# A change to a kernel

A Trainium2 kernel in Tile for eight cores. Each change is traced through the code before it is run; then its result is given, and at the end why.

## The inputs

From the reference program:

~~~python
kernel_name = 'mk_prb_d1_jaxref_r4_321df6'
_drawn_inputs = setup_float32
def setup_float32(seed: int=0):
    np.random.seed(seed)
    _w = jnp.asarray
    def _L0_attn_setup():
        import jax, jax.numpy as jnp
        import numpy as np
        NUM_HEADS = 16
        ROPE_BASE = 10000.0
        def _rotate_half(x):
            half = x.shape[-1] // 2
            x1, x2 = (x[..., :half], x[..., half:])
            return jnp.concatenate((-x2, x1), axis=-1)
        def _rope_cos_sin(seq_len, dim, dtype):
            inv_freq = 1.0 / ROPE_BASE ** (jnp.arange(0, dim, 2, dtype=jnp.float32) / dim)
            t = jnp.arange(seq_len, dtype=jnp.float32)
            freqs = jnp.einsum('i,j->ij', t, inv_freq)
            emb = jnp.concatenate((freqs, freqs), axis=-1)
            return (emb.astype(dtype), None)
        key = jax.random.key(0)
        k1, k2, k3 = jax.random.split(key, 3)
        B, S, D = (4, 256, 512)
        return {'hidden_states': jax.random.normal(k1, (B, S, D), dtype=jnp.float32), 'w_qkv': jax.random.normal(k2, (3 * D, D), dtype=jnp.float32) * 0.02, 'b_qkv': jax.random.normal(k3, (3 * D,), dtype=jnp.float32) * 0.02}
    _L0_attn_in = _L0_attn_setup()
    def _L0_ffn_setup():
        import jax, jax.numpy as jnp
        import numpy as np
        GROUP_SIZE = 64
        def ternary_quant(w_fp32, g=GROUP_SIZE):
            w = w_fp32.astype(jnp.bfloat16)
            w_g = w.reshape(-1, g)
            scale = jnp.clip(jnp.mean(jnp.abs(w_g), axis=-1, keepdims=True), 1e-08, None)
            q = jnp.clip(jnp.round(w_g / scale), -1, 1)
            w_hat = (q * scale).reshape(w.shape)
            return w + jax.lax.stop_gradient(w_hat - w)
        def rms_norm(x):
            eps = jnp.finfo(x.dtype).eps.astype(jnp.float32)
            xf = x.astype(jnp.float32)
            inv = jax.lax.rsqrt(jnp.mean(xf * xf, axis=-1, keepdims=True) + eps)
            return (xf * inv).astype(x.dtype)
        key = jax.random.key(0)
        k1, k2, k3 = jax.random.split(key, 3)
        B, S, D = (2, 512, 512)
        H = 4 * D
        x = jax.random.normal(k1, (B, S, D), dtype=jnp.float32).astype(jnp.bfloat16)
        w_gate_up = jax.random.normal(k2, (2 * H, D), dtype=jnp.float32) * 0.02
        w_proj = jax.random.normal(k3, (D, H), dtype=jnp.float32) * 0.02
        return {'x': x, 'w_gate_up': w_gate_up, 'w_proj': w_proj}
    _L0_ffn_in = _L0_ffn_setup()
    _d = {'L0_attn_hidden_states': _L0_attn_in['hidden_states'], 'L0_attn_w_qkv': _L0_attn_in['w_qkv'], 'L0_attn_b_qkv': _L0_attn_in['b_qkv'], 'L0_ffn_w_gate_up': _L0_ffn_in['w_gate_up'], 'L0_ffn_w_proj': _L0_ffn_in['w_proj']}
    _x0 = _d['L0_attn_hidden_states']
    _d['L0_attn_hidden_states'] = jax.random.normal(jax.random.fold_in(jax.random.key(0), 1), (1, 4096, 512), dtype=_x0.dtype)
    del _x0
    return _d
def setup_float32(seed=0):
    import zlib
    import numpy as np
    out = dict(_drawn_inputs(seed))
    spreads = {}
    factors = {'L0_attn_w_qkv': 2.983, 'L0_attn_b_qkv': 3.284}
    for name, (base, spread) in spreads.items():
        noise = np.random.default_rng([zlib.crc32(name.encode()), seed]).standard_normal(out[name].shape)
        drawn = base * np.exp(spread * noise) if base else spread * noise
        out[name] = jnp.asarray(drawn.astype(out[name].dtype))
    for name, factor in factors.items():
        out[name] = (out[name] * factor).astype(out[name].dtype)
    return out
def setup_inputs():
    return {k: jnp.asarray(v).astype(jnp.bfloat16) for k, v in setup_float32(0).items()}
~~~

## The kernel

This version passes the check below. Parts that the changes do not touch are left out, as marked.

~~~python
import math
import numpy as np
import concourse.bass as bass
from concourse import mybir
F32 = mybir.dt.float32
BF = mybir.dt.bfloat16
I32 = mybir.dt.int32
ALU = mybir.AluOpType
ACT = mybir.ActivationFunctionType
AX = mybir.AxisListType
ENG = mybir.EngineType
GROUPS = [list(range(8))]
EIGHT = ("core_a", "core_b", "hbm")
S, D, HD = 4096, 512, 32
SCALE = 1.0 / math.sqrt(HD)
TOP = 86.0
PAIR_LIMIT = (TOP / SCALE) ** 2 * 0.97
VS = 2.0 ** -20
L_LOW, L_HIGH, L_FLOOR = VS * math.exp(-50.0), VS * math.exp(TOP - 0.5), 1e-32
# ... lines 20 to 29 left out
def rope_tables():
    inv = 1.0 / 10000.0 ** (np.arange(0, HD, 2, dtype=np.float32) / HD)
    ang = np.arange(S, dtype=np.float32)[None, :] * inv.astype(np.float32)[:, None]
# ... lines 33 to 36 left out
def kernel(tc, ins, outs):
# ... lines 38 to 40 left out
    wqkv, bqkv = ins["L0_attn_w_qkv"], ins["L0_attn_b_qkv"]
    wgu_in, wp_in = ins["L0_ffn_w_gate_up"], ins["L0_ffn_w_proj"]
# ... lines 43 to 46 left out
    id_d = nc.inline_tensor(np.eye(128).astype(ml_dtypes.bfloat16), name="ident")
    bones_d = nc.inline_tensor(np.kron(np.eye(4), np.ones((32, 1))).astype(ml_dtypes.bfloat16), name="bones")
    PSUM = bass.MemoryType.PSUM
    with (
        tc.tile_pool(name="const", bufs=1) as cp,
        tc.tile_pool(name="work", bufs=2) as wk,
        tc.tile_pool(name="pp", bufs=6) as ppool,
        tc.tile_pool(name="psS", bufs=3, space=PSUM) as psS,
        tc.tile_pool(name="psV", bufs=1, space=PSUM) as psV,
        tc.tile_pool(name="psF", bufs=1, space=PSUM) as psF,
        tc.tile_pool(name="scratch", bufs=1, space=bass.MemoryType.DRAM) as dp,
    ):
        xT = [cp.tile([128, 8, 4, 128], BF, name=f"xT{i}") for i in range(4)]
        orecv = [xT[s // 2][:, 4 * (s % 2):4 * (s % 2) + 4].rearrange("p r k t -> p (r k t)").rearrange("p (r f) -> p r f", r=8)
                 for s in range(8)]
        wgu = cp.tile([128, 4, 8, 4, 128], BF, name="wgu")
        wp = cp.tile([128, 8, 2, 512], BF, name="wp")
        frecv = [cp.tile([128, 8, 64], BF, name=f"frecv{i}") for i in range(4)]
        fsend = [cp.tile([128, 8, 64], BF, name=f"fsend{i}") for i in range(4)]
        QK = cp.tile([128, S], BF, name="QK")
        KQ = cp.tile([128, S], BF, name="KQ")
        V = cp.tile([128, 32, 2, 33], BF, name="V")
        hT = cp.tile([128, 16, 512], BF, name="hT")
        xn, gu_raw, gu_q, guT = (hT[:, 4 * a:4 * a + 4, :] for a in range(4))
        mine = cp.tile([128, 4, 4, 128], BF, name="mine")
        xt = cp.tile([128, 4, 512], BF, name="xt")
        attn = cp.tile([128, 8, 256], BF, name="attn")
        qk_d = dp.tile([128, S], BF, name="qk_d")
        wp_raw = cp.tile([128, 4, 256], BF, name="wp_raw")
        wp_q = cp.tile([128, 4, 256], BF, name="wp_q")
        wpT = cp.tile([128, 2, 512], BF, name="wpT")
        ident = cp.tile([128, 128], BF, name="ident")
        bones = cp.tile([128, 4], BF, name="bones")
        wq_raw = cp.tile([128, 512], BF, name="wq_raw")
        wv_raw = cp.tile([64, 512], BF, name="wv_raw")
        wA = cp.tile([128, 4, 128], BF, name="wA")
        wV = cp.tile([128, 4, 64], BF, name="wV")
        bqk = cp.tile([128, 1], BF, name="bqk")
        bcol = cp.tile([128, 1], F32, name="bcol")
        bv = cp.tile([128, 64], BF, name="bv")
        bvs = cp.tile([128, 64], F32, name="bvs")
        mhalf = cp.tile([128, 4], F32, name="mhalf")
        cmask = cp.tile([128, 2, 128], F32, name="cmask")
        onesrow = cp.tile([1, 128], BF, name="onesrow")
        ones32 = cp.tile([128, 128], F32, name="ones32")
# ... lines 92 to 98 stand in the diff
        cnt = cp.tile([128, 1], I32, name="cnt")
        order = tc.manual_schedule()
# ... lines 101 to 134 stand in the diff
        nc.vector.memset(run[:], 0.0)
        nc.vector.memset(gfin[:], 1.0)
        coll = tc.collective(
            replica_groups=GROUPS, sems=21,
            shared_outs=[*(t[:] for t in xT), wgu[:], wp[:], *(t[:] for t in frecv)])
        with coll as cc:
            def gather(sem, dst, src, dst_tile):
                inc = cc.remote_dma_broadcast_einops(dst, src, remote_sem=cc.sems[sem], repeat="R p f -> S p R f")
                cc.wait_inc(cc.sems[sem], inc, acquire=[dst_tile])
            tq = psS.tile([128, 4, 128], BF, name="tq", tag="S")
            for kd in range(4):
                nc.tensor.transpose(tq[:, kd, :], wq_raw[:, 128 * kd:128 * kd + 128], ident[:])
            tv = psS.tile([128, 4, 64], BF, name="tv", tag="S")
            for kd in range(4):
                nc.tensor.transpose(tv[:, kd, :], wv_raw[:, 128 * kd:128 * kd + 128], ident[0:64, 0:64])
            nc.scalar.copy(wA[:], tq[:])
            nc.scalar.activation(wV[:], tv[:], ACT.Copy, scale=VS)
            mvs = []
            def ln_stats(i):
                st = wk.tile([128, 6], F32, name="st")
                mv = wk.tile([128, 2], F32, name="mv", bufs=4)
                nc.vector.bn_stats(st[:], xt[:, i, :])
                nc.vector.bn_aggr(mv[:], st[:])
                nc.vector.tensor_scalar(mv[:, 1:2], mv[:, 1:2], LN_EPS, None, op0=ALU.add)
                nc.gpsimd.tensor_tensor(rstd[:, i:i + 1], mv[:, 1:2], mhalf[:, 0:1], op=ALU.pow)
                mvs.append(mv)
            def ln_apply(i):
                nc.vector.tensor_scalar(xn[:, i, :], xt[:, i, :], mvs[i][:, 0:1], rstd[:, i:i + 1],
                                        op0=ALU.subtract, op1=ALU.mult)
                tp = psS.tile([128, 4, 128], BF, name="tp", tag="S")
                for kd in range(4):
                    nc.tensor.transpose(tp[:, kd, :], xn[:, i, 128 * kd:128 * kd + 128], ident[:])
                nc.scalar.copy(mine[:, i, :, :], tp[:])
            def send_x(i):
                gather(i, xT[i][:].rearrange("p r k t -> p r (k t)"), mine[:, i, :, :].rearrange("p k t -> p (k t)"), xT[i][:])
            quant = {}
            def quant_a(key, raw, qt, n):
                g = n // 64
                src = raw.rearrange("p (g e) -> p g e", e=64)
                sc = cp.tile([128, g], F32, name=f"sc{key}")
                scb = cp.tile([128, g], BF, name=f"scb{key}")
                inv = cp.tile([128, g], F32, name=f"inv{key}")
                nc.vector.tensor_reduce(sc[:], src, axis=AX.X, op=ALU.add, apply_absolute_value=True)
                nc.vector.tensor_scalar(scb[:], sc[:], 1.0 / 64, 1e-8, op0=ALU.mult, op1=ALU.max)
                nc.vector.reciprocal(inv[:], scb[:])
                q = qt.rearrange("p (g e) -> p g e", e=64)
                nc.gpsimd.tensor_tensor(q, src, inv[:].unsqueeze(2).to_broadcast([128, g, 64]), op=ALU.mult)
                quant[key] = (qt, q, scb, g)
            def quant_b(key):
                qt, q, scb, g = quant[key]
                nc.vector.tensor_scalar(qt, qt, MAGIC, MAGIC, op0=ALU.add, op1=ALU.subtract)
                nc.vector.tensor_scalar(qt, qt, 1.0, -1.0, op0=ALU.min, op1=ALU.max)
                nc.gpsimd.tensor_tensor(q, q, scb[:].unsqueeze(2).to_broadcast([128, g, 64]), op=ALU.mult)
            def gu_send(m):
                tw = psF.tile([128, 4, 128], BF, name="tw", tag="F")
                for kd in range(4):
                    nc.tensor.transpose(tw[:, kd, :], gu_q[:, m, 128 * kd:128 * kd + 128], ident[:])
                dst = guT[:, m, :].rearrange("p (k t) -> p k t", k=4)
                nc.scalar.copy(dst, tw[:])
                gather(4 + m, wgu[:, m].rearrange("p r k t -> p r (k t)"), guT[:, m, :], wgu[:, m])
            def wp_send():
                for hb in range(2):
                    tw = psF.tile([128, 4, 128], BF, name="tw", tag="F")
                    for m in range(4):
# ... lines 199 to 237 stand in the diff
                    for kd in range(4):
                        nc.tensor.matmul(ps[:, r, :], xT[i][:, r, kd, :], wV[:, kd, :], start=kd == 0, stop=kd == 3)
# ... lines 240 to 277 stand in the diff
                ps = psF.tile([128, 512], F32, name="ps", tag="F")
                for kd in range(4):
                    nc.tensor.matmul(ps[:], wgu[:, m, r, kd, :], mine[:, :, kd, :], start=kd == 0, stop=kd == 3)
                gc = wk.tile([128, 512], F32, name="gc")
                nc.vector.tensor_copy(gc[:], ps[:])
                gates_m1[k] = gc
            def ffn_act(k):
                gc = gates_m1[k]
                th = wk.tile([128, 512], F32, name="th")
                nc.scalar.activation(th[:], gc[:], ACT.Tanh, scale=0.5)
                m1 = wk.tile([128, 512], F32, name="m1")
                nc.vector.scalar_tensor_tensor(m1[:], th[:], 1.0, gc[:], op0=ALU.add, op1=ALU.mult)
                gates_m1[k] = m1
            def ffn_up(k):
                m, r = k // 4, k % 4
                hi = 4 * r + m
                ps = psF.tile([128, 512], F32, name="ps", tag="F")
                for kd in range(4):
                    nc.tensor.matmul(ps[:], wgu[:, m, 4 + r, kd, :], mine[:, :, kd, :], start=kd == 0, stop=kd == 3)
                nc.vector.scalar_tensor_tensor(hT[:, hi, :], gates_m1[k][:], 0.5, ps[:], op0=ALU.mult, op1=ALU.mult)
                if k == 0:
                    nc.gpsimd.tensor_tensor(ssacc[:], hT[:, hi, :], hT[:, hi, :], op=ALU.mult)
                else:
                    hsq = wk.tile([128, 512], F32, name="hsq")
                    nc.gpsimd.tensor_tensor(hsq[:], hT[:, hi, :], hT[:, hi, :], op=ALU.mult)
                    nc.gpsimd.tensor_tensor(ssacc[:], ssacc[:], hsq[:], op=ALU.add)
            def ffn_ss():
                ps = psF.tile([128, 4], F32, name="ps", tag="F")
                for tt in range(4):
                    nc.tensor.matmul(ps[:, tt:tt + 1], ssacc[:, 128 * tt:128 * tt + 128], ones32[:, 0:1], start=True, stop=True)
                ssm = wk.tile([128, 4], F32, name="ssm")
                nc.vector.tensor_scalar(ssm[:], ps[:], 1.0 / 2048, RMS_EPS, op0=ALU.mult, op1=ALU.add)
                nc.gpsimd.tensor_tensor(rr[:], ssm[:], mhalf[:], op=ALU.pow)
            proj_ps = {}
            def ffn_proj(tt, part):
                if part == 0:
                    proj_ps[tt] = psF.tile([128, 512], F32, name="ps", tag="F")
                ps = proj_ps[tt]
                for m in range(4 * part, 4 * part + 4):
                    nc.tensor.matmul(ps[:], hT[:, m, 128 * tt:128 * tt + 128], wp[:, m // 2, m % 2, :], start=m == 0, stop=m == 15)
                if part == 3:
                    nc.vector.scalar_tensor_tensor(fsend[tt][:], ps[:].rearrange("p (s f) -> p s f", s=8), rr[:, tt:tt + 1],
                                                   xt[:, tt, :].rearrange("p (s f) -> p s f", s=8), op0=ALU.mult, op1=ALU.add)
                    inc = cc.remote_dma_broadcast_einops(frecv[tt][:], fsend[tt][:], remote_sem=cc.sems[9 + tt], rearrange="R p S f -> S p R f")
                    cc.wait_inc(cc.sems[9 + tt], inc, acquire=[frecv[tt][:]])
            units = []
            for s in range(8):
                units += [(s, "A", 4 * s), (s, "B", 4 * s + 1), (s, "C", 4 * s + 2)]
                units += [(s, "full", kb) for kb in range(4 * s)]
            n_units = len(units)
            last = {u[0]: n for n, u in enumerate(units)}
            probs = {}
            def segs(u):
                s, kind, kb = u
                if kind in ("full", "A"):
                    return [(kb, 0, 0)]
# ... lines 334 to 340 stand in the diff
                    s = u[0]
                    g = 64 * (n % 2)
                    kt, qt = (KQ, QK) if g == 0 else (QK, KQ)
                    ps = psS.tile([128, 2, 512], F32, name="sc", tag="S")
                    tiles[n] = ps
                    for h in range(2):
                        p0 = g + 32 * h
                        for kb, qb, col in segs(u):
                            w = 128 * (4 - qb)
                            nc.tensor.matmul(ps[:, h, col:col + w], kt[p0:p0 + 32, 128 * kb:128 * kb + 128],
                                             qt[p0:p0 + 32, 512 * s + 128 * qb:512 * s + 512],
                                             start=True, stop=True, tile_position=(p0, 0))
                for n in ns:
                    u = units[n]
                    ps = tiles[n]
                    if u[1] != "full":
# ... lines 357 to 369 stand in the diff
                s = u[0]
                P = probs.pop(n)
                first = s not in acc
                if first:
                    acc[s] = psV.tile([128, 4, 2, 33], F32, name="acc")
                a = acc[s]
                done = n == last[s]
                for kb, qb0, col in segs(u):
                    for h in range(2):
                        for qb in range(qb0, 4):
                            c = col + 128 * (qb - qb0)
                            nc.tensor.matmul(a[:, qb, h, :], P[:, h, c:c + 128], V[:, kb, h, :],
                                             start=first, stop=(done and h == 1 and qb == 3), skip_group_check=True)
                            first = False
                if s == 7 and u[1] == "C":
                    nc.vector.tensor_copy(lall[:, 56:64].rearrange("p (q h) -> p q h", q=4), a[:, :, :, 32])
                if done:
                    av = wk.tile([128, 4, 2, 33], F32, name="av")
                    nc.vector.tensor_copy(av[:], a[:])
                    l = av[:, :, :, 32]
                    if s < 7:
                        nc.vector.tensor_copy(lall[:, 8 * s:8 * s + 8].rearrange("p (q h) -> p q h", q=4), l)
                    rl = wk.tile([128, 4, 2, 1], F32, name="rl")
                    nc.vector.tensor_scalar(rl[:, :, :, 0], l, L_FLOOR, None, op0=ALU.max)
                    nc.vector.reciprocal(rl[:], rl[:])
                    if s == 7:
                        nc.vector.tensor_scalar(rl[:], rl[:], gfin[:], None, op0=ALU.mult)
                    nc.vector.tensor_tensor(attn[:, s, :].rearrange("p (q h d) -> p q h d", q=4, h=2), av[:, :, :, 0:32],
                                            rl[:].to_broadcast([128, 4, 2, 32]), op=ALU.mult)
            def flag():
                lm = wk.tile([128, 2], F32, name="lm")
                nc.vector.tensor_reduce(lm[:, 0:1], lall[:], axis=AX.X, op=ALU.min)
                nc.vector.tensor_reduce(lm[:, 1:2], lall[:], axis=AX.X, op=ALU.max)
                nc.vector.tensor_scalar(lm[:, 0:1], lm[:, 0:1], L_LOW, None, op0=ALU.is_lt)
                nc.vector.tensor_scalar(lm[:, 1:2], lm[:, 1:2], L_HIGH, None, op0=ALU.is_gt)
                nv = wk.tile([1, 1], F32, name="nv")
                nc.vector.tensor_scalar(nv[:], run[:], PAIR_LIMIT, None, op0=ALU.is_gt)
                ps = psF.tile([128, 1], F32, name="ps", tag="F")
# ... lines 408 to 412 left out
            def safe_path():
# ... lines 414 to 421 left out
                    nc.sync.dma_start(out=ka[:, h, :], in_=qk_d[64 + 32 * h:96 + 32 * h, :])
                kidx = mine[:].rearrange("p i k t -> p (i k t)").bitcast(F32)
                mk = xt[:].rearrange("p i c -> p (i c)").bitcast(F32)
                qidx = wk.tile([128, 4], F32, name="qidx", bufs=1)
                nc.gpsimd.iota(kidx, pattern=[[1, 1024]], base=0, channel_multiplier=0, allow_small_or_imprecise_dtypes=True)
                nc.gpsimd.iota(qidx[:], pattern=[[-1024, 4]], base=0, channel_multiplier=1, allow_small_or_imprecise_dtypes=True)
                av_ = attn[:].rearrange("p s f -> p (s f)")
                with tc.For_i(0, 32, 1) as qb:
                    for h in range(2):
                        p0 = 32 * h
                        for c in range(4):
                            ps = psS.tile([128, 2, 512], F32, name="sc", tag="S")
                            for e in range(2):
                                k0 = 1024 * c + 512 * e
                                nc.tensor.matmul(ps[:, e, :], qa[:, h, bass.ds(qb * 128, 128)], ka[:, h, k0:k0 + 512], start=True, stop=True)
                            nc.vector.tensor_scalar(mk, kidx, qidx[:, c:c + 1], -1e30, op0=ALU.is_gt, op1=ALU.mult)
                            nc.vector.scalar_tensor_tensor(sc[:, 1024 * c:1024 * c + 1024], ps[:].rearrange("p e f -> p (e f)"), SCALE,
                                                           mk, op0=ALU.mult, op1=ALU.add)
                        mxr = wk.tile([128, 1], F32, name="mxr")
                        nc.vector.tensor_reduce(mxr[:], sc, axis=AX.X, op=ALU.max)
                        nc.vector.tensor_scalar(mxr[:], mxr[:], -1.0, None, op0=ALU.mult)
                        nc.scalar.activation(P, sc, ACT.Exp, bias=mxr[:])
                        for c in range(4):
                            tp = psS.tile([128, 8, 128], BF, name="tp", tag="S")
                            for e in range(8):
                                nc.tensor.transpose(tp[:, e, :], P[:, 1024 * c + 128 * e:1024 * c + 128 * e + 128], ident[:])
                            nc.vector.tensor_copy(PT[:, 8 * c:8 * c + 8, :], tp[:])
                        o = psF.tile([128, 33], F32, name="o", tag="F")
                        for k in range(32):
                            nc.tensor.matmul(o[:], PT[:, k, :], V[:, k, h, :], start=k == 0, stop=k == 31)
                        rl = wk.tile([128, 1], F32, name="rlf")
                        nc.vector.reciprocal(rl[:], o[:, 32:33])
                        nc.vector.tensor_scalar(av_[:, bass.ds(qb * 64 + p0, 32)], o[:, 0:32], rl[:], None, op0=ALU.mult)
                    nc.vector.tensor_scalar(qidx[:], qidx[:], 128.0, None, op0=ALU.add)
# ... lines 456 to 462 stand in the diff
            def store(s):
                with nc.allow_non_contiguous_dma(reason="128-byte runs"):
                    for qb in range(4):
# ... lines 466 to 513 stand in the diff
            aux = {}
            seq = []
# ... lines 516 to 526 stand in the diff
                    seq.append(("v", int(tok[1]), lambda i=int(tok[1]): v_chunk(i, psF, "F")))
                elif tok == "f":
                    k = sum(1 for e in seq if e[0] == "gate")
                    seq.append(("gate", k, lambda k=k: ffn_gate(k)))
                    seq.append(("up", k, lambda k=k: ffn_up(k)))
                elif tok == "ss":
                    seq.append(("ss", 0, ffn_ss))
# ... lines 534 to 554 stand in the diff
            checked = False
            sent = 0
            stored = 0
# ... lines 558 to 567 stand in the diff
                    pv(n)
                    if units[n][0] == 7 and units[n][1] == "C":
                        flag_b = max(b + 1, end_main)
                queue = ns
                if b in main:
# ... lines 573 to 579 stand in the diff
                    checked = True
                    cv = nc.values_load(cnt[0:1, 0:1], min_val=0, max_val=1000)
                    with tc.If(cv > 0):
                        safe_path()
                if checked and sent < 7:
                    finish(sent)
                    sent += 1
                    if sent - stored > 3:
                        store(stored)
                        stored += 1
            for n in queue:
                pv(n)
            while sent < 8:
                finish(sent)
                sent += 1
            while stored < 8:
                store(stored)
                stored += 1
            order.__exit__(None, None, None)
~~~

## The check

Each version is built for the chip and then run in the instruction-level simulator with its race detector on. The run must end, and the outputs must be finite and agree with the reference within bounds. A version can fail by a data race, a semaphore race, a deadlock, NaN or inf, wrong values, a read of memory that it has not written, or a refusal by the build. The simulator fills memory that was never written with NaN and refuses most reads of bytes that still belong to an earlier tile. Tile gives a tile its slot at its first write; tiles of one tag take their slots in the order in which the code first writes them, while other ready work may be reordered; a deadlock over slots is found when the kernel is built.

## Change 1, to the kernel above

~~~diff
--- before.py
+++ after.py
@@ -92,7 +92,7 @@
         ssacc = cp.tile([128, 512], F32, name="ssacc")
         rr = cp.tile([128, 4], F32, name="rr")
         rstd = cp.tile([128, 4], F32, name="rstd")
-        kp = cp.tile([1, 5, 2], F32, name="kp")
+        kp = cp.tile([1, 2], F32, name="kp")
         run = cp.tile([1, 1], F32, name="run")
         lall = cp.tile([128, 64], F32, name="lall")
         gfin = cp.tile([128, 1], F32, name="gfin")
@@ -101,34 +101,34 @@
         order.__enter__()
         pid = nc.sync.partition_id()
         nc.gpsimd.memset(mhalf[:], -0.5)
-        for i in range(4):
-            nc.sync.dma_start(out=xt[:, i, :], in_=x[0, bass.ds(pid * 128 + i * 1024, 128), :])
+        x4 = x[0].rearrange("(i t) c -> t i c", i=4)
+        nc.sync.dma_start(out=xt[:, 0, :], in_=x4[bass.ds(pid * 128, 128), 0, :])
+        nc.sync.dma_start(out=xt[:, 1:4, :], in_=x4[bass.ds(pid * 128, 128), 1:4, :])
         nc.scalar.dma_start(out=ident[:], in_=id_d[:, :])
         wsrc = wqkv[:, :].rearrange("(h t d) c -> t h d c", h=2, t=3)
-        for h in range(2):
-            for t in range(2):
-                nc.scalar.dma_start(out=wq_raw[64 * t + 32 * h:64 * t + 32 * h + 32, :], in_=wsrc[t, h])
-        for h in range(2):
-            nc.scalar.dma_start(out=wv_raw[32 * h:32 * h + 32, :], in_=wsrc[2, h])
+        for t in range(2):
+            nc.scalar.dma_start(out=wq_raw[64 * t:64 * t + 64, :], in_=wsrc[t])
+        nc.scalar.dma_start(out=wv_raw[:], in_=wsrc[2])
         cs = [None] * 8
         def load_cs(j):
-            cs[j] = wk.tile([128, 2, 512], BF, name="cs", bufs=3)
+            cs[j] = wk.tile([128, 2, 512], BF, name="cs", bufs=4)
             nc.sync.dma_start(out=cs[j][:, 0, :], in_=cos_d[:, 512 * j:512 * j + 512])
             nc.sync.dma_start(out=cs[j][:, 1, :], in_=sin_d[:, 512 * j:512 * j + 512])
         with nc.allow_non_contiguous_dma(reason="bias columns"):
+            bsrc = bqkv[:].rearrange("(h t d) -> t h d", h=2, t=3)
             for t in range(2):
-                for h in range(2):
-                    b0 = 96 * h + 32 * t
-                    nc.scalar.dma_start(out=bqk[64 * t + 32 * h:64 * t + 32 * h + 32, :], in_=bqkv[b0:b0 + 32].unsqueeze(1))
-            for h in range(2):
-                nc.scalar.dma_start(out=bv[:, 32 * h:32 * h + 32], in_=bqkv[96 * h + 64:96 * h + 96].partition_broadcast(128))
-        for m in range(4):
-            nc.sync.dma_start(out=gu_raw[:, m, :], in_=wgu_in[128 * m:128 * m + 128, :])
+                nc.gpsimd.dma_start(out=bqk[64 * t:64 * t + 64, :], in_=bsrc[t].unsqueeze(2))
+            nc.gpsimd.dma_start(out=bv[:].rearrange("p (h d) -> p h d", h=2), in_=bsrc[2].partition_broadcast(128))
+        nc.sync.dma_start(out=gu_raw[:], in_=wgu_in[:, :].rearrange("(m p) c -> p m c", p=128))
         load_cs(0)
         load_cs(1)
         nc.sync.dma_start(out=bones[:], in_=bones_d[:, :])
         nc.sync.dma_start(out=wp_raw[:], in_=wp_in[:, :].rearrange("(m p) c -> p m c", p=128))
         load_cs(2)
+        load_cs(3)
+        warm = cp.tile([1, 1], F32, name="warm")
+        nc.vector.memset(warm[:], 0.0)
+        nc.scalar.activation(warm[:], warm[:], ACT.Exp)
         nc.vector.memset(onesrow[:], 1.0)
         nc.vector.memset(ones32[:], 1.0)
         nc.vector.memset(kp[:], 0.0)
@@ -199,39 +199,50 @@
                         nc.tensor.transpose(tw[:, m, :], wp_q[:, m, 128 * hb:128 * hb + 128], ident[:])
                     nc.vector.tensor_copy(wpT[:, hb, :], tw[:].rearrange("p m t -> p (m t)"))
                 gather(8, wp[:].rearrange("p r k t -> p r (k t)"), wpT[:].rearrange("p k t -> p (k t)"), wp[:])
-            raws, qbs = {}, {}
+            raws, qbs, sqs, mxs = {}, {}, {}, {}
             def qk_mm(j, pool, tag):
                 i, r0 = j // 2, 4 * (j % 2)
                 ps = pool.tile([128, 512], F32, name="ps", tag=tag)
                 for kd in range(4):
                     nc.tensor.matmul(ps[:], wA[:, kd, :], xT[i][:, r0:r0 + 4, kd, :], start=kd == 0, stop=kd == 3)
                 qb = wk.tile([128, 512], BF, name="qb", bufs=3)
+                sq = wk.tile([128, 512], BF, name="sq")
                 if j < 2:
                     nc.scalar.activation(qb[:], ps[:], ACT.Identity, bias=bcol[:, 0:1])
+                    nc.scalar.activation(sq[:], ps[:], ACT.Square, bias=bcol[:, 0:1])
                 else:
                     nc.vector.tensor_scalar(qb[:], ps[:], bcol[:, 0:1], None, op0=ALU.add)
-                qbs[j] = qb
-            def square(j):
-                sq = wk.tile([128, 512], BF, name="sq")
-                nc.gpsimd.tensor_tensor(sq[:], qbs[j][:], qbs[j][:], op=ALU.mult)
-                raws["sq", j] = sq
-            def rope(j, pool_cos=True):
+                    nc.gpsimd.tensor_tensor(sq[:], qb[:], qb[:], op=ALU.mult)
+                qbs[j], sqs[j] = qb, sq
+            def rope(j, between=()):
+                between = list(between)
+                def fill():
+                    if between:
+                        between.pop(0)()
                 qb = qbs[j]
                 sh = wk.tile([128, 512], BF, name="sh")
                 t1 = wk.tile([128, 512], BF, name="t1")
-                raw = QK[:, 0:512] if j == 0 else wk.tile([128, 512], BF, name="raw", bufs=3)[:]
-                (nc.gpsimd if pool_cos else nc.vector).tensor_tensor(t1[:], qb[:], cs[j][:, 0, :], op=ALU.mult)
+                if j % 2 == 0:
+                    raws[j // 2] = wk.tile([128, 1024], BF, name="raw")
+                raw = raws[j // 2][:, 512 * (j % 2):512 * (j % 2) + 512]
+                nc.gpsimd.tensor_tensor(t1[:], qb[:], cs[j][:, 0, :], op=ALU.mult)
                 nc.vector.stream_shuffle(sh[:], qb[:], [(a + 16) % 32 for a in range(32)])
+                fill()
                 nc.vector.tensor_tensor(sh[:], sh[:], cs[j][:, 1, :], op=ALU.mult)
+                fill()
                 nc.vector.tensor_tensor(raw, t1[:], sh[:], op=ALU.add)
-                raws[j] = raw
-                if j + 3 < 8:
-                    load_cs(j + 3)
+                while between:
+                    fill()
+                if j + 4 < 8:
+                    load_cs(j + 4)
                 nc.sync.dma_start(out=qk_d[:, 512 * j:512 * j + 512], in_=raw)
-            def swap(j):
-                sl = slice(512 * j, 512 * j + 512)
-                nc.vector.tensor_copy(KQ[0:64, sl], QK[64:128, sl])
-                nc.vector.tensor_copy(KQ[64:128, sl], QK[0:64, sl])
+            def swap(sl, eng=None):
+                if eng is nc.scalar:
+                    nc.scalar.copy(KQ[0:64, sl], QK[64:128, sl])
+                    nc.scalar.copy(KQ[64:128, sl], QK[0:64, sl])
+                else:
+                    nc.vector.tensor_copy(KQ[0:64, sl], QK[64:128, sl])
+                    nc.vector.tensor_copy(KQ[64:128, sl], QK[0:64, sl])
             def v_chunk(i, pool, tag):
                 ps = pool.tile([128, 8, 64], F32, name="ps", tag=tag)
                 for r in range(8):
@@ -240,38 +251,54 @@
                 nc.vector.tensor_tensor(
                     V[:, 8 * i:8 * i + 8, :, 0:32], ps[:].rearrange("p r (h d) -> p r h d", h=2),
                     bvs[:].rearrange("p (h d) -> p h d", h=2).unsqueeze(1).to_broadcast([128, 8, 2, 32]), op=ALU.add)
-            rows, gates = {}, {}
+            gates = {}
             def norm1(j):
                 ps = psF.tile([4, 512], F32, name="ps", tag="F")
-                nc.tensor.matmul(ps[:], bones[:], raws["sq", j][:], start=True, stop=True)
-                mx = wk.tile([4, 4], BF, name="mx")
-                nc.vector.tensor_reduce(mx[:], ps[:].rearrange("p (b t) -> p b t", b=4), axis=AX.X, op=ALU.max)
-                rows[j] = mx
-            def norm2(j):
-                ps = psF.tile([1, 4, 4], F32, name="ps", tag="F")
-                for g in range(4):
-                    nc.tensor.matmul(ps[:, g, :], ident[0:4, g:g + 1], rows[j][:], start=True, stop=True)
-                row = wk.tile([1, 4, 4], F32, name="row")
-                nc.vector.tensor_copy(row[:], ps[:])
-                for b in range(4):
-                    nc.vector.tensor_tensor(kp[:, b + 1, :], kp[:, b, :], row[:, 2:4, b], op=ALU.max)
-                pr = wk.tile([1, 2, 4], F32, name="pr")
-                nc.vector.tensor_tensor(pr[:], row[:, 0:2, :], kp[:, 0:4, :].rearrange("p b h -> p h b"), op=ALU.mult)
+                nc.tensor.matmul(ps[:], bones[:], sqs[j][:], start=True, stop=True)
+                if j % 2 == 0:
+                    mxs[j // 2] = wk.tile([4, 2, 4], BF, name="mx")
+                nc.vector.tensor_reduce(mxs[j // 2][:, j % 2, :], ps[:].rearrange("p (b t) -> p b t", b=4), axis=AX.X, op=ALU.max)
+            def norm2_ops(i):
+                ps = psF.tile([1, 4, 8], F32, name="ps", tag="F")
+                q = wk.tile([1, 2, 8], F32, name="row")
+                k1, k2, k3, k4 = (wk.tile([1, 2, 9], F32, name=f"kp{a}") for a in range(4))
+                pr = wk.tile([1, 2, 8], F32, name="pr")
                 rm = wk.tile([1, 1], F32, name="rm")
-                nc.vector.tensor_reduce(rm[:], pr[:].rearrange("p h b -> p (h b)"), axis=AX.X, op=ALU.max)
-                nc.vector.tensor_tensor(run[:], run[:], rm[:], op=ALU.max)
                 gt = wk.tile([1, 1], BF, name="gt")
-                nc.vector.tensor_scalar(gt[:], run[:], PAIR_LIMIT, None, op0=ALU.is_le)
-                nc.vector.tensor_copy(kp[:, 0, :], kp[:, 4, :])
-                gates[j] = gt
-            def norm3(j):
+                gates[i] = gt
+                def shift(dst, src, n):
+                    def f():
+                        nc.vector.tensor_copy(dst[:, :, 0:n], src[:, :, 0:n])
+                        nc.vector.tensor_tensor(dst[:, :, n:9], src[:, :, n:9], src[:, :, 0:9 - n], op=ALU.max)
+                    return f
+                def start():
+                    for g in range(4):
+                        nc.tensor.matmul(ps[:, g, :], ident[0:4, g:g + 1], mxs[i][:].rearrange("p c b -> p (c b)"), start=True, stop=True)
+                    nc.vector.tensor_copy(k1[:, :, 1:9], ps[:, 2:4, :])
+                    nc.vector.tensor_copy(k1[:, :, 0], kp[:])
+                    nc.vector.tensor_copy(q[:], ps[:, 0:2, :])
+                def last():
+                    nc.vector.tensor_copy(kp[:], k1[:, :, 8])
+                    nc.vector.tensor_tensor(run[:], run[:], rm[:], op=ALU.max)
+                    nc.vector.tensor_scalar(gt[:], run[:], PAIR_LIMIT, None, op0=ALU.is_le)
+                def prod():
+                    nc.vector.tensor_tensor(pr[:], q[:], k1[:, :, 0:8], op=ALU.mult)
+                    nc.vector.tensor_reduce(rm[:], pr[:].rearrange("p h b -> p (h b)"), axis=AX.X, op=ALU.max)
+                return [start, shift(k2, k1, 1), shift(k3, k2, 2), shift(k4, k3, 4), shift(k1, k4, 8), prod, last]
+            def norm2(i):
+                for f in norm2_ops(i):
+                    f()
+            gbs = {}
+            def norm3(i):
                 ps = psF.tile([128, 1], F32, name="ps", tag="F")
-                nc.tensor.matmul(ps[:], onesrow[:], gates[j][:], start=True, stop=True)
-                sl = slice(512 * j, 512 * j + 512)
+                nc.tensor.matmul(ps[:], onesrow[:], gates[i][:], start=True, stop=True)
                 gb = wk.tile([128, 1], F32, name="gb")
                 nc.vector.tensor_copy(gb[:], ps[:])
-                nc.vector.tensor_scalar(QK[:, sl], raws[j], gb[:], None, op0=ALU.mult)
-                swap(j)
+                gbs[i] = gb
+            def gate_qk(i, c0, c1, eng=None):
+                sl = slice(1024 * i + c0, 1024 * i + c1)
+                nc.vector.tensor_scalar(QK[:, sl], raws[i][:, c0:c1], gbs[i][:], None, op0=ALU.mult)
+                swap(sl, eng)
             gates_m1 = {}
             def ffn_gate(k):
                 m, r = k // 4, k % 4
@@ -334,7 +361,7 @@
                 if kind == "B":
                     return [(kb, 1, 0), (kb + 2, 3, 384)]
                 return [(kb, 2, 0)]
-            def scores(ns):
+            def scores(ns, after_first=None):
                 tiles = {}
                 for n in ns:
                     u = units[n]
@@ -357,13 +384,13 @@
                         for kb, qb, col in segs(u):
                             blk = ps[:, :, col:col + 128]
                             nc.vector.scalar_tensor_tensor(blk, blk, TOP / SCALE, cmask[:], op0=ALU.min, op1=ALU.add)
-                        if u[0] == 0:
-                            rest = ps[:, :, 128:{"A": 512, "B": 384, "C": 256}[u[1]]]
-                            nc.vector.tensor_scalar(rest, rest, TOP / SCALE, None, op0=ALU.min)
                     P = ppool.tile([128, 2, 512], BF, name="P")
                     w = 256 if u[1] == "C" else 512
                     nc.scalar.activation(P[:, :, 0:w], ps[:, :, 0:w], ACT.Exp, scale=SCALE)
                     probs[n] = P
+                    if after_first is not None:
+                        after_first()
+                        after_first = None
             acc = {}
             def pv(n):
                 u = units[n]
@@ -456,7 +483,7 @@
                 nc.vector.tensor_tensor(frecv[3][:, 4:8, :], frecv[3][:, 4:8, :], attn[:, 7, :].rearrange("p (q f) -> p q f", q=4), op=ALU.add)
             def finish(s):
                 i, r0 = s // 2, 4 * (s % 2)
-                fin = wk.tile([128, 256], BF, name="fin", bufs=8)
+                fin = wk.tile([128, 256], BF, name="fin", bufs=5)
                 nc.vector.tensor_tensor(fin[:].rearrange("p (q f) -> p q f", q=4), attn[:, s, :].rearrange("p (q f) -> p q f", q=4),
                                         frecv[i][:, r0:r0 + 4, :], op=ALU.add)
                 gather(12 + 1 + s, orecv[s], fin[:], orecv[s])
@@ -466,48 +493,53 @@
                         r = 512 * s + 128 * qb
                         nc.sync.dma_start(out=out[0, r:r + 128, :].rearrange("p (r f) -> p r f", r=8),
                                           in_=orecv[s][:, :, 64 * qb:64 * qb + 64])
+            scratch = psS.tile([128, 512], F32, name="scratch", tag="S")
             ln_stats(0)
             ln_stats(1)
             ln_apply(0)
             ln_stats(2)
             ln_apply(1)
-            send_x(0)
             ln_stats(3)
             ln_apply(2)
+            send_x(0)
+            ln_apply(3)
             send_x(1)
             nc.vector.tensor_copy(bcol[:], bqk[:])
             nc.vector.tensor_scalar(bvs[:], bv[:], VS, None, op0=ALU.mult)
-            ln_apply(3)
-            for m in range(2):
+            def qa_(m):
                 quant_a(f"g{m}", gu_raw[:, m, :], gu_q[:, m, :], 512)
+            qa_(0)
             send_x(2)
+            qa_(1)
             send_x(3)
+            quant_b("g0")
+            qa_(2)
+            quant_b("g1")
+            qa_(3)
+            gu_send(0)
+            quant_b("g2")
+            gu_send(1)
+            quant_b("g3")
+            gu_send(2)
+            for _ in range(8):
+                nc.tensor.matmul(scratch[:], ident[:], mine[:, 0, :, :], start=True, stop=True)
             nc.gpsimd.memset(V[:, :, :, 32:33], VS)
             nc.gpsimd.memset(cmask[:], 0.0)
             nc.gpsimd.affine_select(out=cmask[:], in_=cmask[:], pattern=[[0, 2], [1, 128]], compare_op=ALU.is_ge,
                                     fill=-1.0e5, base=0, channel_multiplier=-1)
-            quant_b("g0")
-            quant_b("g1")
-            gu_send(0)
-            quant_a("g2", gu_raw[:, 2, :], gu_q[:, 2, :], 512)
             qk_mm(0, psS, "S")
             qk_mm(1, psS, "S")
-            rope(0, pool_cos=False)
-            swap(0)
-            square(0)
-            square(1)
+            norm1(0)
+            norm1(1)
+            rope(0)
+            rope(1, norm2_ops(0))
+            norm3(0)
+            gate_qk(0, 0, 512)
             v_chunk(0, psS, "S")
             scores([0, 1])
-            rope(1, pool_cos=False)
-            norm1(0)
-            norm1(1)
+            gate_qk(0, 512, 1024)
             scores([2])
-            norm2(0)
-            norm2(1)
-            norm3(1)
-            gu_send(1)
-            quant_b("g2")
-            quant_a("g3", gu_raw[:, 3, :], gu_q[:, 3, :], 512)
+            gu_send(3)
             pv(0)
             pv(1)
             main = {}
@@ -516,11 +548,10 @@
             def do_qk(j):
                 def f():
                     qk_mm(j, psF, "F")
-                    square(j)
                     rope(j)
                 return ("qk", j, f)
-            for tok in (["q2", "v1", "q3"] + ["f"] * 3 + ["q4", "v2"] + ["f"] * 4 + ["q5"] + ["f"] * 4 + ["q6", "v3"]
-                        + ["f"] * 3 + ["q7"] + ["f"] * 2 + ["ss"] + ["p0", "p1", "p2", "p3"]):
+            for tok in (["q2", "q3", "v1"] + ["f"] * 3 + ["q4", "q5", "v2"] + ["f"] * 7 + ["q6", "q7", "v3"] + ["f"] * 6 + ["ss"]
+                        + ["p0", "p1", "p2", "p3"]):
                 if tok[0] == "q":
                     seq.append(do_qk(int(tok[1])))
                 elif tok[0] == "v":
@@ -534,21 +565,24 @@
                 else:
                     for part in range(4):
                         seq.append(("p", 0, lambda tt=int(tok[1]), part=part: ffn_proj(tt, part)))
-            first_b = 1
+            first_b = 0
             for a, (kind, j, f) in enumerate(seq):
                 b = first_b + a
                 main[b] = (kind, j, f)
-                if kind == "qk":
-                    early = j <= 3
-                    for d, g in ((1 if early else 2, norm1), (2 if early else 3, norm2), (2 if early else 4, norm3)):
-                        aux.setdefault(b + d, []).append(lambda g=g, j=j: g(j))
-            aux.setdefault(2, []).append(lambda: gu_send(2))
-            aux.setdefault(2, []).append(lambda: quant_b("g3"))
-            aux.setdefault(3, []).append(lambda: gu_send(3))
-            aux.setdefault(4, []).append(lambda: quant_a("p", wp_raw[:].rearrange("p m c -> p (m c)"), wp_q[:].rearrange("p m c -> p (m c)"), 1024))
-            aux.setdefault(7, []).append(lambda: quant_b("p"))
-            aux.setdefault(11, []).append(wp_send)
+                if kind == "qk" and j % 2:
+                    i = j // 2
+                    late = 0 if j == 3 else 1
+                    aux.setdefault(b + late, []).append(lambda j=j: norm1(j - 1))
+                    aux.setdefault(b + 1 + late, []).append(lambda j=j: norm1(j))
+                    aux.setdefault(b + 2 + late, []).append(lambda i=i: norm2(i))
+                    aux.setdefault(b + (2 if j == 3 else 4), []).append(lambda i=i: norm3(i))
+                    aux.setdefault(b + (2 if j == 3 else 4), []).append(lambda i=i: gate_qk(i, 0, 512))
+                    aux.setdefault(b + (2 if j == 3 else 4), []).append(lambda i=i: gate_qk(i, 512, 1024))
+            aux.setdefault(6, []).append(lambda: quant_a("p", wp_raw[:].rearrange("p m c -> p (m c)"), wp_q[:].rearrange("p m c -> p (m c)"), 1024))
+            aux.setdefault(9, []).append(lambda: quant_b("p"))
+            aux.setdefault(12, []).append(wp_send)
             end_main = first_b + len(seq)
+            main[0][2]()
             pairs = [[2 * a + 1, 2 * a + 2] for a in range(1, (n_units + 1) // 2)]
             pairs = [[n for n in p if n < n_units] for p in pairs]
             queue = [2]
@@ -558,10 +592,11 @@
             pend_act = None
             flag_b = None
             for b, ns in enumerate(pairs, start=1):
-                scores(ns)
                 if pend_act is not None:
-                    ffn_act(pend_act)
+                    scores(ns, lambda k=pend_act: ffn_act(k))
                     pend_act = None
+                else:
+                    scores(ns)
                 for f in aux.get(b, []):
                     f()
                 for n in queue:
@@ -573,7 +608,7 @@
                     kind, j, f = main[b]
                     f()
                     if kind == "gate":
-                        ffn_act(j)
+                        pend_act = j
                 if flag_b == b:
                     flag()
                 if not checked and flag_b is not None and b > flag_b and b >= end_main:
~~~

### Trace

1. The hunks, in order.
 - `kp` shrinks from [1,5,2] to [1,2].
 - The input loads are merged: `x4` views, `wsrc[t]`, `bsrc[t]` on gpsimd, and one `gu_raw` load. `cs` goes to 4 buffers. `warm` is new.
 - `qk_mm` makes `sq` itself. `rope` takes fill callbacks, and `raw` becomes [128,1024] per pair of chunks. `swap` takes a slice.
 - `norm1` fills a pair's `mx` in two calls, one per chunk; `norm2` and `norm3` work on pairs; `gate_qk` is new.
 - `scores` gets `after_first`, and the `rest` clamp for s=0 goes.
 - `fin` goes from 8 to 5 buffers.
 - Startup order changes, and a PSUM tile `scratch` of tag "S" is added.
 - The main schedule has new tokens, `first_b = 0`, new aux offsets and a deferred `ffn_act`.

2. Loads. `x4` is "(i t) c -> t i c" with t of 1024. Core pid, i=2 reads rows 2048+128·pid onward, which is the old `pid * 128 + i * 1024`. `xt[:, 1:4, :]` and its source are both [128,3,512]. `gu_raw[:]` and its source are both [128,4,512]. `bv` viewed as [128,2,32] meets `bsrc[2].partition_broadcast(128)`, also [128,2,32].

3. Does `wq_raw[64*t:64*t+64, :]` match `wsrc[t]`? The destination is [64,512] and the source [2,32,512]; `bqk` is [64,1] against [2,32,1]. Counts agree (32768 and 64). Flat order also agrees: h outer, d inner, so partition 64t+32h+d receives row 96h+32t+d, as before. Only the source has a nested outer dimension; the SBUF side still steps partitions in dim 0 alone, which the Trainium skill's DMA page demands. Whether `dma_start` insists on equal ranks is builder behaviour that no printed line decides. This stays open as a small risk.

4. SBUF space, per partition. Constants: `xT` 32768, `wgu` 32768, `wp` 16384, `hT` 16384, QK and KQ 16384, `frecv` and `fsend` 8192, V 4224, `mine`, `xt` and `attn` 12288, the three wp tiles 6144, and the rest with padding about 9.2 KB, giving about 154750. Work: `cs` 8192, `qb` 3072, `sq`, `sh` and `t1` 6144, `raw` 4096, `gc`, `th`, `m1` and `hsq` 16384, `av` 2112, `fin` 2560, and small tiles including `kp0` to `kp3` (96·2·4 = 768) about 1.9 KB, giving about 44450. `pp` is 12288. The sum is about 211490 against about 212,800. The printed tiles fit with about 1.3 KB left. Growth is `cs` +2048, `raw` +1024, `kp0`–`kp3` +768, `fin` −1536, roughly 2.3 KB. Lines 408-412 and 414-421 may hold more tiles and cannot be counted.

5. PSUM banks. `psS` has three slots of `sc`, [128,2,512] F32 = 2 banks each, so 6; `psV` 1; `psF` 1; total 8. `scratch` is 2 KiB and shares tag "S", so nothing grows. It is declared before the first `tp` but first written by the eight warm-up matmuls. Its slot comes then and is freed after the last of them. Nobody reads it. The operands `ident` and `mine[:, 0, :, :]` (filled by `ln_apply(0)`) are written by then.

6. The rope pair tile. `rope(0)` creates `raws[0]` and writes columns 0:512; `rope(1)` writes 512:1024. `gate_qk(0, 0, 512)` reads only the written half, and the second half is written by then too. With two buffers, `raws[2]` at q4 (b=9) needs `raws[0]` free. Its readers are two gate multiplies and two DMAs into `qk_d`, all issued in startup. `load_cs(j + 4)` follows all uses of `cs[j]`, so four slots suffice. `sq` has two slots; `norm1(0)` and `norm1(1)` read both before q2 writes another.

7. The prefix maximum. `k1` columns 1..8 take key rows `ps[:, 2:4, :]`, column 0 takes `kp`. Shifts 1, 2, 4 and 8 copy columns 0..n-1 and take the maximum for n..8, so all nine columns of `k2`, `k3`, `k4` and again `k1` are written. `prod` uses `k1[:, :, 0:8]`: query block b times keys of blocks before b. The old code used `kp[:, 0:4]`, equally exclusive. `kp` then takes column 8, and `last` runs after `prod` supplies `rm`. The matmul takes lhsT [4,1] and rhs [4,8], matching `ps[:, g, :]`; `mx` is filled by two `norm1` calls first.

8. Could the one-slot `psF` trap `norm2_ops(0)`? Its `ps` is first written in `start()`, after both `norm1` tiles were reduced, and is last read by the `q` copy inside `start()`. No other tag "F" write lies between, and `norm3(0)` comes after. It closes.

9. Does removing the `rest` clamp expose an overflow? Chunk 0 was ungated before; now `gate_qk(0, 0, 512)` multiplies by `gbs[0]`, which is 0 when the pair bound is exceeded. Diagonal blocks are still clamped with `cmask`. `run` still feeds `flag`, so the trigger for the slow path is kept.

10. Schedule. seq indices are q2 0, q3 1, v1 2, three f as 3..8, q4 9, q5 10, v2 11, seven f as 12..25, q6 26, q7 27, v3 28, six f as 29..40, ss 41, p 42..57; the f count is 16. `main[0][2]()` runs before the loop.
 - For j=3 (b=1): `norm1(2)` at 1, `norm1(3)` at 2 after q3 ran at 1; `norm2`, `norm3` and gate at 3 in list order. s=2 begins at unit 10, in pair b=4. v1 at 2 precedes its PV.
 - For j=5 (b=10): norms at 11, 12 and 13, gate at 14; unit 36 falls at b=17.
 - For j=7 (b=27): gate at 31; unit 78 falls at b=38.
 - s=1 needs 512:1024, gated before `scores([2])`.
Every read comes after its gate.

11. `ffn_act` deferred: the gate at b sets `pend_act`; at b+1 `scores` calls it after its first Exp, before `main[b+1]`, which is that k's `up`. Every gate is followed by its up, and no pair list is empty (67 pairs, last [135]). `ffn_proj` holds the single F slot from part 0 to 3 over b=42..57; the aux entries end at 31 and `flag` comes at 58 or later, so nothing else wants F inside.

12. Collective order and `fin`. Sends run x0..x3, g0..g3, wp alike on every core, each with its own semaphore index. `gu_send(m)` follows `quant_b(m)`, and `gu_send(3)` precedes the first `ffn_gate` (b=3). With five `fin` slots, `finish(5)` waits for send 0, whose targets `orecv[0]` alias `xT[0]`, last read in startup. No cycle appears.

13. Engines. `Square` reads PSUM on ScalarE; gpsimd touches only `qb` and `sq` in SBUF; `warm` is memset before its Exp.

14. Weighing. No certain fault was found. The riskiest new access is the pair tile `raw`, closed by the gate reads issued before q4 reuses it. What remains open is the rank difference of the weight loads and the narrow SBUF margin. The forecast is that the version passes, with a build refusal the likeliest failure.

Verdict before the run: it passes the check (chance of passing: 76 in 100).

### Result

The version passed the check.

## Why change 1 passed

A near version read memory that it had not written, or went out of bounds:

~~~text
concourse.bass_interp.WorkerFailure: Worker process crashed during simulation: 1 (exit code 1), 2 (exit code 1), 3 (exit code 1), 4 (exit code 1), 5 (exit code 1), 6 (exit code 1), 7 (exit code 1), 8 (exit code 1)
Worker 1 raised RuntimeError: Attempt to read data for sbuf tensor KQ_129 (id: 21) accessed memory that's uninitialized
(The other workers' errors are in this exception's `raised`, and on stderr.)
~~~

From that version to this one:

~~~diff
--- before.py
+++ after.py
@@ -566,5 +566,5 @@
                     for part in range(4):
                         seq.append(("p", 0, lambda tt=int(tok[1]), part=part: ffn_proj(tt, part)))
-            first_b = 1
+            first_b = 0
             for a, (kind, j, f) in enumerate(seq):
                 b = first_b + a
@@ -583,4 +583,5 @@
             aux.setdefault(12, []).append(wp_send)
             end_main = first_b + len(seq)
+            main[0][2]()
             pairs = [[2 * a + 1, 2 * a + 2] for a in range(1, (n_units + 1) // 2)]
             pairs = [[n for n in p if n < n_units] for p in pairs]
~~~

The tight place is the gate of key and query chunks 2 and 3. `pairs` puts units 9 and 10 in the loop's turn 4, and unit 10 is the first of s=2: it reads `KQ` as keys from column 1024. Each turn calls `scores` before its `aux` list, so the gate must sit in turn 3 or earlier.

With `first_b = 0`, q3 stands at 1 and `(2 if j == 3 else 4)` puts `gate_qk(1, ...)` at 3, one turn before the read. `main[0][2]()` issues q2 ahead of the loop, because the loop starts at turn 1.

The near version had `first_b = 1` and no such call. There q3 stands at 2 and the gate at 4, after turn 4's `scores`. The matmul of unit 10 therefore precedes, in program order, the only writes of `KQ` columns 1024 to 1535, the two copies in `swap` under `gate_qk(1, 0, 512)`. Its message, "accessed memory that's uninitialized" on `KQ_129`, fits this; the instruction is not named, but unit 10's is the only printed read of `KQ` that is issued before the write of its columns. Waits are derived from the order in which the code issues its accesses, so a read issued before its write gets no wait on that write.

On a chip. No chip run of this version is shown, and a pass in the simulator leaves that open.

The trace in hindsight. The forecast was right. Step 10 decided it: gate at 3, unit 10 in pair 4. Recounted, its positions hold (q4 9, q5 10, gate 14, unit 36 in pair 17, gate 31, unit 78 in pair 38). It does not say that `scores` runs before `aux`, so that the margin is a single turn.

Step 13 is false in "gpsimd touches only `qb` and `sq` in SBUF": `rope` also has it read `cs[j]` and write `t1`; these are SBUF too, so its finding stands.

Step 14 calls `raw` the riskiest access; the near run points to the gate turn instead. The pass settles step 3's rank doubt and step 4's space doubt, which rested partly on left-out lines.

To carry over. When a change moves entries of a software schedule, place each producer and its first consumer by turn number, and check which of them runs first inside a turn, since a producer in the consumer's own turn can come too late.
